# A change to a kernel

A Trainium2 kernel in Tile. Each change is traced through the code before it is run; then its result is given, and at the end why.

## The inputs

The reference program's inputs, by name, type and shape:

~~~text
x: float32 [2, 1024, 256]
ctx_1024: float32 [2, 77, 256]
L0_xattn_ln1_w: float32 [256]
L0_xattn_ln1_b: float32 [256]
L0_xattn_ln2_w: float32 [256]
L0_xattn_ln2_b: float32 [256]
L0_xattn_Wq: float32 [256, 1024]
L0_xattn_Wkv: float32 [256, 2048]
L0_xattn_Wo: float32 [1024, 256]
L0_ffn_Wr: float32 [8, 256]
L0_ffn_br: float32 [8]
L0_ffn_W1: float32 [8, 1024, 256]
L0_ffn_b1: float32 [8, 1024]
L0_ffn_W2: float32 [8, 256, 1024]
L0_ffn_b2: float32 [8, 256]
L0_ffn_gamma: float32 [256]
L0_ffn_beta: float32 [256]
L1_xattn_Wq: float32 [256, 256]
L1_xattn_bq: float32 [256]
L1_xattn_Wk: float32 [256, 256]
L1_xattn_bk: float32 [256]
L1_xattn_Wv: float32 [256, 256]
L1_xattn_bv: float32 [256]
L1_xattn_Wo: float32 [256, 256]
L1_xattn_bo: float32 [256]
L1_ffn_Wr: float32 [256, 8]
L1_ffn_router_bias: float32 [8]
L1_ffn_Wg: float32 [4, 256, 128]
L1_ffn_Wu: float32 [4, 256, 128]
L1_ffn_Wd: float32 [4, 128, 256]
L1_ffn_conv_w: float32 [4, 1, 256]
L1_ffn_conv_b: float32 [256]
~~~

## The kernel

This version passes the check below. Parts that the changes do not touch are left out, as marked.

~~~python
from contextlib import ExitStack
import concourse.bass as bass
import concourse.tile as tile
from concourse import mybir
from concourse.masks import make_identity
from concourse._compat import with_exitstack
F32 = mybir.dt.float32
I32 = mybir.dt.int32
AF = mybir.ActivationFunctionType
ALU = mybir.AluOpType
AX = mybir.AxisListType
PSUM = bass.MemoryType.PSUM
ORDERED = {mybir.EngineType.PE, mybir.EngineType.DVE, mybir.EngineType.Activation, mybir.EngineType.Pool}
P = 128
B, S, D = 2, 1024, 256
C = 77
NT = B * S // P
NBLK = 4
EPS = 1e-5
NEG = -1e30
H0, DH0 = 16, 64
NKEY = S + C
NKT = 9
KB = NKEY // 3
E0, F0 = 8, 1024
NF = F0 // P
TB = 256
# ... lines 28 to 31 left out
H1, DH1 = 16, 16
E1, EM, I1, KC = 8, 4, 128, 4
@with_exitstack
def tile_two_layers(ctx: ExitStack, tc: tile.TileContext, a: dict, out: bass.AP):
# ... lines 36 to 38 left out
    const = ctx.enter_context(tc.tile_pool(name="const", bufs=1))
    small = ctx.enter_context(tc.tile_pool(name="small", bufs=4))
    kvp = ctx.enter_context(tc.tile_pool(name="kv", bufs=1))
    lnp = ctx.enter_context(tc.tile_pool(name="ln", bufs=1))
    rp = ctx.enter_context(tc.tile_pool(name="route", bufs=2))
    ps_t = ctx.enter_context(tc.tile_pool(name="ps_t", bufs=3, space=PSUM))
    xr = const.tile([P, NT, D], F32, tag="xr", name="xr")
    for blk in range(NBLK):
        nc.sync.dma_start(out=xr[:, 4 * blk : 4 * blk + 4, :], in_=x_v[:, 4 * blk : 4 * blk + 4, :])
    ctx_sb = const.tile([C, B, D], F32, tag="ctx", name="ctx_sb")
    nc.scalar.dma_start(out=ctx_sb, in_=a["ctx_1024"].rearrange("b s d -> s b d"))
    ident = const.tile([P, P], F32, tag="ident", name="ident")
# ... lines 51 to 53 left out
    def mat(pool, name, shape, tag, src=None, q=None):
        t = pool.tile(shape, F32, tag=tag, name=tag)
        (q or nc.scalar).dma_start(out=t, in_=a[name] if src is None else src)
        return t
    def rows(pool, name, n, tag, q=None):
        return mat(pool, name, [P, n], tag, a[name].partition_broadcast(P), q)
# ... lines 60 to 77 left out
    def evac(dst, src, scale=None, to=None):
        if to is None:
            turn[0] += 1
            to = nc.scalar if turn[0] % 2 else nc.vector
        if to is nc.scalar:
            if scale is None:
                nc.scalar.copy(dst, src)
            else:
                nc.scalar.activation(dst, src, AF.Copy, scale=scale)
        elif scale is None:
            nc.vector.tensor_copy(dst, src)
        else:
            nc.vector.tensor_scalar_mul(dst, src, scale)
    def ln_measure(srcs, twice=False):
        n, rows = len(srcs), srcs[0].shape[0]
        st = small.tile([P, 4, 6], F32, tag="st", name="st")
        mv = small.tile([P, 4, 2], F32, tag="mv", name="mv")
        for i, s in enumerate(srcs):
            nc.vector.bn_stats(st[:rows, i, :], s)
            nc.vector.bn_aggr(mv[:rows, i, :], st[:rows, i, :])
        ve = small.tile([P, 4], F32, tag="ve", name="ve")
        if twice:
            nc.vector.tensor_scalar(ve[:rows, :n], mv[:rows, :n, 1], 1.0 + EPS, EPS * EPS, ALU.mult, ALU.add)
        else:
            nc.vector.tensor_scalar_add(ve[:rows, :n], mv[:rows, :n, 1], EPS)
        return mv, ve, rows, n
    def ln_power(measured):
        mv, ve, rows, n = measured
        rstd = small.tile([P, 4], F32, tag="rstd", name="rstd")
        nc.gpsimd.tensor_tensor(rstd[:rows, :n], ve[:rows, :n], neghalf[:rows, :n], ALU.pow)
        return mv, rstd
    def ln_stats(srcs, twice=False):
        return ln_power(ln_measure(srcs, twice))
    def ln_apply(dsts, srcs, stats):
        rows = srcs[0].shape[0]
        mv, rstd = stats
# ... lines 114 to 117 left out
    def layernorm(dsts, srcs):
        ln_apply(dsts, srcs, ln_stats(srcs))
# ... lines 120 to 154 left out
    w1a = {
        nm: mat(const, f"L1_xattn_W{nm}", [P, 2, D], "l1w" + nm, a[f"L1_xattn_W{nm}"].rearrange("(c p) d -> p c d", p=P))
        for nm in "kv"
# ... lines 158 to 161 left out
    tok = {}
    wts = const.tile([P, NT, 2], F32, tag="wts", name="wts")
# ... lines 164 to 188 left out
    def route(blk):
        b = blk // 2
        tiles = [4 * blk + i for i in range(4)]
        src = [xr[:, t, :] for t in tiles]
        st = {}
# ... lines 194 to 197 left out
        def values():
            if b not in tok:
                t = kvp.tile([P, 2, NKEY], F32, tag=f"kvT{b}", name=f"tok{b}")
                tok[b] = t.rearrange("p c s -> p (c s)")[:, : 8 * D].rearrange("p (t d) -> p t d", d=D)
            st["t"] = [tok[b][:, t % 8, :] for t in tiles]
            ln_apply(st["t"], src, st["s"])
        def turns():
            st["tT"] = rp.tile([P, 2, 512], F32, tag="tT", name="tT", bufs=1)
            for c in range(2):
                pt = ps_t.tile([P, 512], F32, tag="t", name="pt")
                for i in range(4):
                    nc.tensor.transpose(pt[:, i * P : (i + 1) * P], st["t"][i][:, c * P : (c + 1) * P], ident)
                evac(st["tT"][:, c, :], pt)
# ... lines 211 to 265 left out
        def weigh():
            ex = rp.tile([P, 4, E0], F32, tag="ex", name="ex")
            nc.vector.tensor_tensor(ex, st["lg"], st["m1"].unsqueeze(2).to_broadcast([P, 4, E0]), ALU.subtract)
            nc.scalar.activation(ex, ex, AF.Exp)
            nc.vector.tensor_tensor(ex, ex, st["sel"], ALU.mult)
            sm = rp.tile([P, 4], F32, tag="sm", name="sm")
            nc.vector.tensor_reduce(sm, ex, AX.X, ALU.add)
            nc.vector.reciprocal(sm, sm)
            rw = st["rw"] = rp.tile([P, 4, E0], F32, tag="rw", name="rw")
            nc.vector.tensor_tensor(rw, ex, sm.unsqueeze(2).to_broadcast([P, 4, E0]), ALU.mult)
            tmp = rp.tile([P, 4, E0], F32, tag="tmp", name="tmp")
            for k in range(2):
                nc.vector.tensor_tensor(tmp, rw, st["oh"][k], ALU.mult)
                nc.vector.tensor_reduce(wts[:, 4 * blk : 4 * blk + 4, k], tmp, AX.X, ALU.add)
        def bias():
            pt = ps_t.tile([P, 512], F32, tag="t", name="pt")
# ... lines 282 to 285 left out
            for i2 in range(0, 4, 2):
# ... lines 287 to 296 left out
                dst = tok[b][:, t0 : t0 + 2, :].rearrange("p n d -> p (n d)")
                nc.vector.tensor_tensor(dst, dst, pb, ALU.add)
        class R:
            pass
        for f in (measure, stats, values, turns, choose, place, scatter, weigh, bias):
            setattr(R, f.__name__, staticmethod(f))
        return R
    side = {}
    def side_context():
        ctxT = side["ctxT"] = lnp.tile([P, 2, B, C], F32, tag="ctxT", name="ctxT")
        for b in range(B):
            pt = ps_t.tile([P, 512], F32, tag="t", name="pt")
            for c in range(2):
                nc.tensor.transpose(pt[:, c * C : (c + 1) * C], ctx_sb[:, b, c * P : (c + 1) * P], ident[:C, :C])
            evac(ctxT[:, :, b, :], pt[:, : 2 * C].rearrange("p (c s) -> p c s", c=2))
    def side_keys():
        kT = side["kT"] = lnp.tile([P, 2, B * C], F32, tag="kT1", name="kT1")
        ps = ps_t.tile([P, 512], F32, tag="t", name="pk")
        for c in range(2):
            for ci in range(2):
                nc.tensor.matmul(
                    ps[:, c * B * C : (c + 1) * B * C],
                    w1a["k"][:, ci, c * P : (c + 1) * P],
                    side["ctxT"][:, ci, :, :].rearrange("p b s -> p (b s)"),
                    start=(ci == 0),
                    stop=(ci == 1),
                )
        for c in range(2):
            nc.scalar.activation(
                kT[:, c, :], ps[:, c * B * C : (c + 1) * B * C], AF.Identity, bias=bk1[:, c : c + 1]
            )
    def side_values():
        v1 = side["v1"] = lnp.tile([C, B, D], F32, tag="ch", name="v1")
        ps = ps_t.tile([P, 512], F32, tag="t", name="pv")
        for b in range(B):
            for ci in range(2):
                nc.tensor.matmul(
                    ps[:C, b * D : (b + 1) * D],
                    side["ctxT"][:, ci, b, :],
                    w1a["v"][:, ci, :],
                    start=(ci == 0),
                    stop=(ci == 1),
                )
        nc.vector.tensor_tensor(
            v1, ps[:C, :].rearrange("p (b d) -> p b d", b=B), bv1[:C].unsqueeze(1).to_broadcast([C, B, D]), ALU.add
        )
    def side_spread():
        hm = lnp.tile([P, 4], F32, tag="hm", name="hm")
        nc.vector.tensor_reduce(hm, ident.rearrange("p (r j k) -> p j r k", r=2, j=4), AX.XY, ALU.add)
        kbd = lnp.tile([P, 16 * C], F32, tag="xh", name="kbd")
        kbd = kbd.rearrange("p (c b j s) -> p c b j s", c=2, b=B, j=4)
        for j in range(4):
            nc.gpsimd.tensor_scalar_mul(
                kbd[:, :, :, j, :],
                side["kT"].rearrange("p c (b s) -> p c b s", b=B),
                hm[:, j : j + 1],
            )
        causal = lnp.tile([P, C], F32, tag="causal", name="causal")
        nc.gpsimd.memset(causal, 0.0)
        nc.gpsimd.affine_select(
            out=causal,
            in_=causal,
            compare_op=ALU.is_ge,
            fill=NEG,
            base=0,
# ... lines 362 to 368 stand in the diff
        wp = st.enter_context(tc.tile_pool(name="a_w", bufs=2))
        pj = st.enter_context(tc.tile_pool(name="a_pj", bufs=2))
        pb = st.enter_context(tc.tile_pool(name="a_pb", bufs=2))
        ptp = st.enter_context(tc.tile_pool(name="a_pt", bufs=1))
        ps_s = st.enter_context(tc.tile_pool(name="a_ps_s", bufs=1, space=PSUM))
        ps_v = st.enter_context(tc.tile_pool(name="a_ps_v", bufs=1, space=PSUM))
        def load_group(G):
            g = G % NG
            w = {}
            for nm, src, c0 in (
                ("q", "L0_xattn_Wq", g * GC),
                ("k", "L0_xattn_Wkv", g * GC),
                ("v", "L0_xattn_Wkv", H0 * DH0 + g * GC),
            ):
                w[nm] = wp.tile([P, 2, GC], F32, tag="w" + nm, name=f"w{nm}_{G}")
                nc.sync.dma_start(out=w[nm], in_=a[src][:, c0 : c0 + GC].rearrange("(c p) f -> p c f", p=P))
            w["o"] = wp.tile([P, 2, D], F32, tag="wo", name=f"wo_{G}")
            nc.sync.dma_start(
                out=w["o"], in_=a["L0_xattn_Wo"][g * GC : (g + 1) * GC, :].rearrange("(c p) d -> p c d", p=P)
# ... lines 388 to 390 left out
        def latents(blk):
            b, off = blk // 2, (blk % 2) * 512
            src = [xr[:, 4 * blk + i, :] for i in range(4)]
            st = {}
            def measure():
                st["m"] = ln_measure(src, twice=True)
            def stats():
                st["s"] = ln_power(st["m"])
            def values():
                xh = lnp.tile([P, 16 * C], F32, tag="xh", name="xh")
                st["x"] = xh[:, : 4 * D].rearrange("p (i d) -> p i d", i=4)
                ln_apply([st["x"][:, i, :] for i in range(4)], src, st["s"])
            def turns():
                for c in range(2):
                    pt = ps_t.tile([P, 512], F32, tag="t", name="pt")
                    for i in range(4):
                        nc.tensor.transpose(pt[:, i * P : (i + 1) * P], st["x"][:, i, c * P : (c + 1) * P], ident)
                    dst = kvT[b][:, c, off : off + 512]
                    if c:
                        nc.scalar.activation(dst, pt, AF.Identity, bias=ln2b[:, c : c + 1], scale=ln2w[:, c : c + 1])
                    else:
                        nc.vector.tensor_scalar(dst, pt, ln2w[:, c : c + 1], ln2b[:, c : c + 1], ALU.mult, ALU.add)
            return measure, stats, values, turns
        def contexts():
            src = [ctx_sb[:, b, :] for b in range(B)]
            stats = ln_stats(src)
            ch = lnp.tile([C, B, D], F32, tag="ch", name="ch")
            yield
            ln_apply([ch[:, b, :] for b in range(B)], src, stats)
            for b in range(B):
                for c in range(2):
                    pt = ps_t.tile([P, 512], F32, tag="t", name="pt")
                    nc.tensor.transpose(pt[:, :C], ch[:, b, c * P : (c + 1) * P], ident[:C, :C])
                    nc.vector.tensor_scalar(
                        kvT[b][:, c, S:NKEY], pt[:, :C], ln1w[:, c : c + 1], ln1b[:, c : c + 1], ALU.mult, ALU.add
# ... lines 426 to 429 left out
        def v_part(G, k2):
# ... lines 431 to 434 left out
            ps = ps_t.tile([P, 512], F32, tag="t", name="pv")
# ... lines 436 to 448 left out
        QK = (("q", 0, 512), ("k", 0, 512), ("k", 512, 1024), ("k", 1024, NKEY), ("q", 512, 1024))
        def qk_part(pair, n):
# ... lines 451 to 454 left out
                    pj.tile([P, S], F32, tag="qT", name="qT"),
                    pj.tile([P, NKEY], F32, tag="kT", name="kT"),
                )
            nm, n0, n1 = QK[n]
            dst = qk_of[pair][nm == "k"]
            ps = ps_t.tile([P, 512], F32, tag="t", name="pqk")
# ... lines 461 to 469 left out
        def out_part(G, t2):
            b = G // NG
            oT, wo = oT_of[G], groups[G]["o"]
            ps = ps_t.tile([P, 512], F32, tag="t", name="py")
# ... lines 474 to 482 left out
            dst = xr[:, b * 8 + t2 : b * 8 + t2 + 2, :].rearrange("p n d -> p (n d)")
# ... lines 484 to 486 left out
        def begin(u):
# ... lines 488 to 492 left out
            U.nm = pb.tile([P, 2, 8], F32, tag="nm", name="nm")
# ... lines 494 to 496 left out
        def context_scores(U):
# ... lines 498 to 508 left out
            for j in range(2):
                src = sbs[j][:, : 4 * C].rearrange("p (t s) -> p t s", t=4)
                nb = U.nm[:, 1, 4 * j : 4 * j + 4]
# ... lines 512 to 519 left out
        def score(U, t):
            q0 = U.qb * 512 + t * P
            sc = [ps_s.tile([P, S], F32, tag=f"s{j}", name=f"sc{j}") for j in range(2)]
            for n in range(2):
                for j in range(2):
                    nc.tensor.matmul(
                        sc[j][:, n * 512 : (n + 1) * 512],
                        U.qT[j * DH0 : (j + 1) * DH0, q0 : q0 + P],
                        U.kT[j * DH0 : (j + 1) * DH0, n * 512 : (n + 1) * 512],
                        start=True,
                        stop=True,
                    )
            U.pa[t] = pp.tile([P, 2, S], F32, tag="pa", name="pa")
            for j in range(2):
                r = 4 * j + t
                nc.vector.tensor_reduce(U.nm[:, 0, r : r + 1], sc[j], AX.X, ALU.max, negate=True)
                nc.scalar.activation(
                    U.pa[t][:, j, :], sc[j], AF.Exp, bias=U.nm[:, 0, r : r + 1], accum_out=U.l[:, 0, r : r + 1]
                )
# ... lines 539 to 562 left out
        def turn_tile(U, t, k0):
            if t == 0 and k0 == 0:
                U.pT = [ptp.tile([P, NKT, 512], F32, tag=f"pT{j}", name=f"pT{j}") for j in range(2)]
            for j in range(2):
                ps = ps_t.tile([P, 512], F32, tag="t", name="ptr")
# ... lines 568 to 572 left out
                evac(
                    U.pT[j][:, k0 : k0 + 4, t * P : (t + 1) * P],
                    ps.rearrange("p (n q) -> p n q", n=4),
                    to=(nc.scalar, nc.vector)[j],
                )
        def turn_context(U):
            for j in range(2):
                ps = ps_t.tile([P, 512], F32, tag="t", name="ptr")
# ... lines 581 to 583 left out
        def attend(U, kts):
            G, p = U.pair // 2, U.pair % 2
            v = v_of[G]
            if kts[0] == 0:
                U.po = ps_v.tile([P, 512], F32, tag="o", name="po")
            for kt in kts:
                r = krows(kt)
                for j in range(2):
                    h0 = (2 * p + j) * DH0
                    nc.tensor.matmul(
                        U.po[j * DH0 : (j + 1) * DH0, :],
                        v[:r, kt, h0 : h0 + DH0],
                        U.pT[j][:r, kt, :],
                        start=(kt == 0),
                        stop=(kt == NKT - 1),
                    )
            if kts[-1] == NKT - 1:
                if p == 0 and U.qb == 0:
                    oT_of[G] = pj.tile([P, 2, S], F32, tag="oT", name=f"oT_{G}", bufs=1)
                evac(oT_of[G][:, p, U.qb * 512 : (U.qb + 1) * 512], U.po)
        NPAIR, NU = 2 * B * NG, 4 * B * NG
        routes = [route(blk) for blk in range(NBLK)]
        with tc.manual_schedule(engines=ORDERED):
            fill, late = {}, {}
# ... lines 608 to 636 left out
            for G in range(B * NG):
                items = [lambda G=G, k2=k2: v_part(G, k2) for k2 in range(0, NKT, 2)]
# ... lines 639 to 662 left out
            for n in range(NCLEAR):
                fill.setdefault((2 + n // 4, n % 4), []).append(lambda n=n: clear(n))
            prev = None
            for u in range(NU):
                U = begin(u)
                if u % 4 == 0 and u // 4 + 1 < B * NG:
                    groups[u // 4 + 1] = load_group(u // 4 + 1)
                for t in range(4):
                    if prev is not None and t > 0:
                        turn_tile(prev, t, 0)
                    score(U, t)
                    if prev is None and t == 0:
                        context_scores(U)
                    if prev is not None:
                        if t == 0:
                            context_scores(U)
                            if prev.before is not None:
                                attend(prev.before, range(3, NKT))
# ... lines 681 to 684 left out
                        if t == 3:
                            attend(prev, range(3))
                    if t == 1:
                        sums_context(U)
                    if t == 3:
                        join(U)
                        for it in late.pop(u, []):
                            it()
                        combine(U, u == NU - 1)
                        if prev is not None:
                            turn_context(prev)
                    for it in fill.pop((u, t), []):
                        it()
                    if prev is not None and t > 0:
# ... lines 699 to 701 left out
            assert not late and not fill, (late, fill)
            r, G = routes[2], B * NG - 1
            attend(prev.before, range(3, NKT))
# ... lines 705 to 711 left out
            turn_tile(prev, 1, 4)
            r.values()
            scale_context(prev)
            turn_tile(prev, 2, 0)
            turn_tile(prev, 2, 4)
            turn_context(prev)
            r.turns()
            turn_tile(prev, 3, 0)
            turn_tile(prev, 3, 4)
            r.choose()
            attend(prev, range(4))
            r.place()
            attend(prev, range(4, NKT))
            for i in range(2):
                r.scatter(i)
            out_part(G, 4)
            out_part(G, 6)
            routes[3].measure()
            routes[3].stats()
            for i in range(2, 4):
# ... lines 732 to 745 stand in the diff
    rb1 = rows(lw, "L1_ffn_router_bias", E1, "rb1")
    wg1 = mat(lw, "wg", [P, EM, 2, I1], "wg1", a["L1_ffn_Wg"].rearrange("e (c p) i -> p e c i", p=P))
    wu1 = mat(lw, "wu", [P, EM, 2, I1], "wu1", a["L1_ffn_Wu"].rearrange("e (c p) i -> p e c i", p=P))
# ... lines 749 to 755 stand in the diff
        ps_h = st.enter_context(tc.tile_pool(name="b_ps_h", bufs=3, space=PSUM, reuse_waits="tile"))
        ps_o = st.enter_context(tc.tile_pool(name="b_ps_o", bufs=2, space=PSUM, reuse_waits="tile"))
        def table():
            pn = ps_t.tile([P, 512], F32, tag="t", name="pn")
            nc.tensor.matmul(pn[:, :E0], ones, run[:, NBLK, 0, :], start=True, stop=True)
            n8 = rp.tile([1, E0], F32, tag="n8", name="n8")
            nc.vector.tensor_copy(n8, pn[:1, :E0])
            m8 = rp.tile([1, E0, NK], F32, tag="m8", name="m8")
            nc.vector.tensor_tensor(
                m8,
                n8.unsqueeze(2).to_broadcast([1, E0, NK]),
                kblk[:1].unsqueeze(1).to_broadcast([1, E0, NK]),
                ALU.is_gt,
            )
            more = rp.tile([1, E0], F32, tag="more", name="more")
            nc.vector.tensor_reduce(more, m8, AX.X, ALU.add)
            cum = rp.tile([1, E0], F32, tag="cum", name="cum")
            nc.vector.tensor_copy(cum, more)
            for e in range(1, E0):
                nc.vector.tensor_tensor(cum[:, e : e + 1], cum[:, e - 1 : e], more[:, e : e + 1], ALU.add)
            le = rp.tile([1, NX, E0], F32, tag="le", name="le")
            nc.vector.tensor_tensor(
                le,
                cum.unsqueeze(1).to_broadcast([1, NX, E0]),
                slot[:1].unsqueeze(2).to_broadcast([1, NX, E0]),
# ... lines 781 to 783 left out
            nc.vector.tensor_reduce(ex[:, 0, :], le, AX.X, ALU.add)
            nc.vector.tensor_tensor(le, le, more.unsqueeze(1).to_broadcast([1, NX, E0]), ALU.mult)
            off = rp.tile([1, NX], F32, tag="off", name="off")
            nc.vector.tensor_reduce(off, le, AX.X, ALU.add)
            nc.vector.tensor_tensor(off, slot[:1], off, ALU.subtract)
            used = rp.tile([1, NX], F32, tag="used", name="used")
            nc.vector.tensor_tensor(used, slot[:1], cum[:, E0 - 1 : E0].to_broadcast([1, NX]), ALU.is_lt)
            nc.vector.tensor_scalar(off, off, 1.0, float(TB), ALU.add, ALU.mult)
            nc.vector.tensor_tensor(off, off, used, ALU.mult)
            nc.vector.scalar_tensor_tensor(ex[:, 1, :], ex[:, 0, :], float(CAP), off, ALU.mult, ALU.add)
# ... lines 794 to 798 left out
        def fetch(s):
            if s < E0:
                e, r0 = s, s * CAP
                w1, w2 = experts.pop(s)
# ... lines 803 to 811 left out
            xs = xp.tile([P, TB // P, D], F32, tag="xs", name="xs")
            src = tab_x[r0 : r0 + TB, :] if s < E0 else tab_x[bass.ds(r0, TB), :]
            nc.sync.dma_start(out=xs, in_=src.rearrange("(n p) d -> p n d", p=P))
            pt = ps_t.tile([P, 512], F32, tag="t", name="px")
            for c in range(2):
                for n in range(TB // P):
                    nc.tensor.transpose(
                        pt[:, c * TB + n * P : c * TB + (n + 1) * P], xs[:, n, c * P : (c + 1) * P], ident
                    )
            xT = xp.tile([P, 2, TB], F32, tag="xT", name="xT")
            evac(xT.rearrange("p c q -> p (c q)"), pt)
            return w1, w2, bs, xT
        def up(w1, bs, xT):
            hT = hp.tile([P, NF, TB], F32, tag="hT", name="hT")
            for f2 in range(0, NF, 2):
                ps = ps_h.tile([P, 512], F32, tag="h", name="ph")
                for n in range(2):
                    f = f2 + n
                    for c in range(2):
                        nc.tensor.matmul(
                            ps[:, n * TB : (n + 1) * TB],
# ... lines 833 to 837 left out
                for n in range(2):
                    f = f2 + n
                    src = ps[:, n * TB : (n + 1) * TB]
                    if f2 % 4:
                        nc.scalar.activation(hT[:, f, :], src, AF.Relu, bias=bs[:, f : f + 1])
                    else:
                        nc.vector.tensor_scalar(hT[:, f, :], src, bs[:, f : f + 1], 0.0, ALU.add, ALU.max)
            return hT
        def down(s, w2, hT):
            ps = ps_o.tile([P, 512], F32, tag="o", name="po")
            for i in range(TB // P):
                for f in range(NF):
                    nc.tensor.matmul(
                        ps[:, i * D : (i + 1) * D],
                        hT[:, f, i * P : (i + 1) * P],
                        w2[:, f, :],
                        start=(f == 0),
                        stop=(f == NF - 1),
                    )
            y = yp.tile([P, TB // P, D], F32, tag="y", name="y")
            evac(y.rearrange("p n d -> p (n d)"), ps)
            r0 = where.pop(s)
            dst = tab_y[r0 : r0 + TB, :] if s < E0 else tab_y[bass.ds(r0, TB), :]
            nc.sync.dma_start(out=dst.rearrange("(n p) d -> p n d", p=P), in_=y)
        for blk in range(3, NBLK):
            r = routes[blk]
            r.choose()
            r.place()
# ... lines 866 to 872 stand in the diff
        nxt = fetch(0)
        prev = None
        for s in range(NSLOT):
            w1, w2, bs, xT = nxt
            hT = up(w1, bs, xT)
            if s + 2 < E0:
                experts[s + 2] = load_expert(s + 2)
            if s + 1 < NSLOT:
                nxt = fetch(s + 1)
            if prev is not None:
                down(*prev)
            prev = (s, w2, hT)
            if s % 2 == 0 and s // 2 < NBLK:
# ... lines 886 to 896 stand in the diff
                    out=y,
                    out_offset=None,
# ... lines 899 to 1021 stand in the diff
        rp = st.enter_context(tc.tile_pool(name="d_r", bufs=2, reuse_waits="tile"))
        ps_g = st.enter_context(tc.tile_pool(name="d_ps_g", bufs=2, space=PSUM, reuse_waits="tile"))
        ps_o = st.enter_context(tc.tile_pool(name="d_ps_o", bufs=1, space=PSUM, reuse_waits="tile"))
        dg = one.tile([P, 2, KC, P], F32, tag="dg", name="dg")
        for c in range(2):
            for k in range(KC):
                nc.vector.tensor_scalar_mul(dg[:, c, k, :], ident, cw1[:, c * KC + k : c * KC + k + 1])
        hT = []
        for b in range(B):
            t = one.tile([P, 2, KC - 1 + S], F32, tag=f"hT{b}", name=f"hT{b}")
            for c in range(2):
                nc.gpsimd.memset(t[:, c, : KC - 1], 0.0)
            hT.append(t)
        def prepare2(blk):
            b, off = blk // 2, KC - 1 + (blk % 2) * 512
            tiles = [4 * blk + i for i in range(4)]
            h = wk.tile([P, 4, D], F32, tag="h", name="h")
            layernorm([h[:, i, :] for i in range(4)], [xr[:, t, :] for t in tiles])
            for t in tiles:
                nc.gpsimd.tensor_tensor(xr[:, t, :], xr[:, t, :], cb1, ALU.add)
            for c in range(2):
                pt = ps_t.tile([P, 512], F32, tag="t", name="pt")
                for i in range(4):
                    nc.tensor.transpose(pt[:, i * P : (i + 1) * P], h[:, i, c * P : (c + 1) * P], ident)
                evac(hT[b][:, c, off : off + 512], pt)
            pl = ps_t.tile([P, 512], F32, tag="t", name="pl")
            for i in range(4):
                for c in range(2):
                    nc.tensor.matmul(
                        pl[:, i * E1 : (i + 1) * E1],
                        hT[b][:, c, off + i * P : off + (i + 1) * P],
# ... lines 1053 to 1059 left out
            nc.vector.tensor_tensor(sb, sg, rb1.unsqueeze(1).to_broadcast([P, 4, E1]), ALU.add)
# ... lines 1061 to 1063 left out
            nc.vector.tensor_tensor(sel, sel, sg, ALU.mult)
            sm = rp.tile([P, 4], F32, tag="sm", name="sm")
            nc.vector.tensor_reduce(sm, sel, AX.X, ALU.add)
            nc.vector.tensor_scalar_add(sm, sm, 1e-9)
            nc.vector.reciprocal(sm, sm)
            cw = rp.tile([P, 4, E1], F32, tag="cw", name="cw")
            nc.vector.tensor_tensor(cw, sel, sm.unsqueeze(2).to_broadcast([P, 4, E1]), ALU.mult)
            for i, t in enumerate(tiles):
                nc.vector.scalar_tensor_tensor(
                    xr[:, t, :], h[:, i, :], cw[:, i, EM : EM + 1], xr[:, t, :], ALU.mult, ALU.add
                )
                nc.vector.scalar_tensor_tensor(
                    xr[:, t, :], h[:, i, :], cw[:, i, EM + 2 : EM + 3], xr[:, t, :], ALU.mult, ALU.add
                )
                nc.vector.tensor_scalar(h[:, i, :], h[:, i, :], 0.0, cw[:, i, EM + 3 : EM + 4], ALU.max, ALU.mult)
                nc.gpsimd.tensor_tensor(xr[:, t, :], xr[:, t, :], h[:, i, :], ALU.add)
            return cw
        def mlp(blk):
            b, off = blk // 2, KC - 1 + (blk % 2) * 512
            hid = wk.tile([P, EM, 512], F32, tag="hid", name="hid")
            for e in range(EM):
                pg = ps_g.tile([P, 512], F32, tag="g", name="pg")
                pu = ps_g.tile([P, 512], F32, tag="u", name="pu")
                for w, ps in ((wg1, pg), (wu1, pu)):
# ... lines 1088 to 1091 left out
                sl = wk.tile([P, 512], F32, tag="sl", name="sl")
# ... lines 1093 to 1133 left out
        for blk in range(NBLK):
# ... lines 1135 to 1186 left out
~~~

## The check

Each version is built for the chip and then run in the instruction-level simulator with its race detector on. The run must end, and the outputs must be finite and agree with the reference within bounds. A version can fail by a data race, a semaphore race, a deadlock, NaN or inf, wrong values, a read of memory that it has not written, or a refusal by the build. The simulator fills memory that was never written with NaN and refuses most reads of bytes that still belong to an earlier tile. Tile gives a tile its slot at its first write; tiles of one tag take their slots in the order in which the code first writes them, while other ready work may be reordered; a deadlock over slots is found when the kernel is built.

## Change 1, to the kernel above

~~~diff
--- before.py
+++ after.py
@@ -362,7 +362,17 @@
             pattern=[[-1, C]],
             channel_multiplier=1,
         )
-        return kbd, side["v1"], causal
+        nc.gpsimd.tensor_scalar_mul(bq1, bq1, 0.25)
+        v1p = lw.tile([C, B, H1, 32], F32, tag="v1p", name="v1p")
+        nc.gpsimd.memset(v1p, 0.0)
+        nc.gpsimd.memset(v1p[:, :, :, DH1 : DH1 + 1], 1.0)
+        nc.gpsimd.tensor_copy(v1p[:, :, :, :DH1], side["v1"].rearrange("s b (h d) -> s b h d", h=H1))
+        spread = lw.tile([P, 4, 32], F32, tag="spread", name="spread")
+        for i in range(4):
+            nc.gpsimd.tensor_copy(
+                spread[:, i, :], ident[:, 32 * i + DH1 : 32 * i + DH1 + 1].to_broadcast([P, 32])
+            )
+        return kbd, v1p, spread.rearrange("p i m -> p (i m)"), causal
     NG, GC = 4, H0 * DH0 // 4
     with ExitStack() as st:
         pp = st.enter_context(tc.tile_pool(name="a_p", bufs=5))
@@ -732,14 +742,19 @@
                 r.scatter(i)
             routes[3].values()
             routes[3].turns()
-    fw = ctx.enter_context(tc.tile_pool(name="fw", bufs=2, reuse_waits="tile"))
+    moe = ExitStack()
+    fw = moe.enter_context(tc.tile_pool(name="fw", bufs=2, reuse_waits="tile"))
     experts = {e: load_expert(e) for e in range(2)}
-    lw = ctx.enter_context(tc.tile_pool(name="lw", bufs=1, reuse_waits="tile"))
+    lw = ctx.enter_context(tc.tile_pool(name="lw", bufs=1, side="right", reuse_waits="tile"))
     b1 = mat(lw, "L0_ffn_b1", [P, E0 * NF], "b1")
-    for nm in "qo":
-        w1a[nm] = mat(lw, f"L1_xattn_W{nm}", [P, 2, D], "l1w" + nm, a[f"L1_xattn_W{nm}"].rearrange("(c p) d -> p c d", p=P))
+    w1a["q"] = mat(lw, "L1_xattn_Wq", [P, 2, D], "l1wq", a["L1_xattn_Wq"].rearrange("(c p) d -> p c d", p=P))
+    woP = lw.tile([P, 4, D], F32, tag="woP", name="woP")
+    nc.gpsimd.memset(woP, 0.0)
+    wo_v = a["L1_xattn_Wo"].rearrange("(n i d) o -> i d n o", i=4, d=DH1)
+    for i in range(4):
+        nc.scalar.dma_start(out=woP[32 * i : 32 * i + DH1, :, :], in_=wo_v[i])
+    nc.scalar.dma_start(out=woP[DH1 : DH1 + 1, 0, :], in_=a["L1_xattn_bo"].unsqueeze(0))
     bq1 = mat(lw, "L1_xattn_bq", [P, 2], "bq1")
-    bo1 = rows(lw, "L1_xattn_bo", D, "bo1")
     gamma = rows(lw, "L0_ffn_gamma", D, "gamma")
     beta = rows(lw, "L0_ffn_beta", D, "beta")
     wr1 = mat(lw, "L1_ffn_Wr", [P, 2, E1], "wr1", a["L1_ffn_Wr"].rearrange("(c p) e -> p c e", p=P))
@@ -749,7 +764,7 @@
     wd1 = mat(lw, "wd", [P, EM, D], "wd1", a["L1_ffn_Wd"].rearrange("e i d -> i e d"))
     cw1 = mat(lw, "cw", [P, 2 * KC], "cw1", a["L1_ffn_conv_w"])
     cb1 = rows(lw, "L1_ffn_conv_b", D, "cb1")
-    with ExitStack() as st:
+    with moe as st:
         xp = st.enter_context(tc.tile_pool(name="b_x", bufs=3, reuse_waits="tile"))
         hp = st.enter_context(tc.tile_pool(name="b_h", bufs=2, reuse_waits="tile"))
         yp = st.enter_context(tc.tile_pool(name="b_y", bufs=2, reuse_waits="tile"))
@@ -866,7 +881,7 @@
             for i in range(4):
                 r.scatter(i)
         ei = table()
-        kbd, v1, causal = side_spread()
+        kbd, v1p, spread, causal = side_spread()
         for blk in range(2, NBLK):
             routes[blk].weigh()
             routes[blk].bias()
@@ -886,11 +901,14 @@
                 for t in range(4 * (s // 2), 4 * (s // 2) + 4):
                     nc.gpsimd.tensor_tensor(xr[:, t, :], xr[:, t, :], beta, ALU.add)
         down(*prev)
-    gp = ctx.enter_context(tc.tile_pool(name="b_g", bufs=4, reuse_waits="tile"))
-    def collect(blk):
-        tiles = [4 * blk + i for i in range(4)]
-        acc = [tok[t // 8][:, t % 8, :] for t in tiles]
-        for i, t in enumerate(tiles):
+    with ExitStack() as st:
+        gp = st.enter_context(tc.tile_pool(name="b_g", bufs=16, reuse_waits="tile"))
+        wk = st.enter_context(tc.tile_pool(name="c_wk", bufs=1, reuse_waits="tile"))
+        ps_s = st.enter_context(tc.tile_pool(name="c_ps_s", bufs=2, space=PSUM, reuse_waits="tile"))
+        ps_v = st.enter_context(tc.tile_pool(name="c_ps_v", bufs=1, space=PSUM, reuse_waits="tile"))
+        got, stat = {}, {}
+        def gather(t):
+            got[t] = []
             for k in range(2):
                 y = gp.tile([P, D], F32, tag="yt", name="yt")
                 nc.gpsimd.indirect_dma_start(
@@ -899,123 +917,231 @@
                     in_=tab_y[:, :],
                     in_offset=bass.IndirectOffsetOnAxis(ap=pos[:, t, k : k + 1], axis=0),
                 )
-                nc.vector.scalar_tensor_tensor(acc[i], y, wts[:, t, k : k + 1], acc[i], ALU.mult, ALU.add)
-        mv, rstd = ln_stats(acc)
-        for i, t in enumerate(tiles):
-            nc.vector.scalar_tensor_tensor(acc[i], acc[i], mv[:, i, 0:1], gamma, ALU.subtract, ALU.mult)
+                got[t].append(y)
+        def acc(t):
+            return tok[t // 8][:, t % 8, :]
+        def weigh(t):
+            for k, y in enumerate(got.pop(t)):
+                nc.vector.scalar_tensor_tensor(acc(t), y, wts[:, t, k : k + 1], acc(t), ALU.mult, ALU.add)
+        def measure0(ts):
+            stat[0, ts[0]] = ln_measure([acc(t) for t in ts])
+        def measure1(ts):
+            stat[1, ts[0]] = ln_measure([xr[:, t, :] for t in ts])
+        def power(n, ts):
+            stat[n, ts[0]] = ln_power(stat[n, ts[0]])
+        def apply0(ts):
+            mv, rstd = stat.pop((0, ts[0]))
+            for i, t in enumerate(ts):
+                nc.vector.scalar_tensor_tensor(acc(t), acc(t), mv[:, i, 0:1], gamma, ALU.subtract, ALU.mult)
+                nc.vector.scalar_tensor_tensor(
+                    xr[:, t, :], acc(t), rstd[:, i : i + 1], xr[:, t, :], ALU.mult, ALU.add
+                )
+        h_of, hT_of, qT_of, pr_of, pT_of, raw_of, aT_of = {}, {}, {}, {}, {}, {}, {}
+        def shift(ts):
+            mv, rstd = stat[1, ts[0]]
+            nb = small.tile([P, 4], F32, tag="nb", name="nb")
             nc.vector.scalar_tensor_tensor(
-                xr[:, t, :], acc[i], rstd[:, i : i + 1], xr[:, t, :], ALU.mult, ALU.add
+                nb[:, : len(ts)], mv[:, : len(ts), 0], -1.0, rstd[:, : len(ts)], ALU.mult, ALU.mult
             )
-    with ExitStack() as st:
-        wk = st.enter_context(tc.tile_pool(name="c_wk", bufs=2, reuse_waits="tile"))
-        ps_s = st.enter_context(tc.tile_pool(name="c_ps_s", bufs=2, space=PSUM, reuse_waits="tile"))
-        ps_v = st.enter_context(tc.tile_pool(name="c_ps_v", bufs=1, space=PSUM, reuse_waits="tile"))
-        def prepare1(blk):
-            tiles = [4 * blk + i for i in range(4)]
-            h = wk.tile([P, 4, D], F32, tag="h", name="h")
-            layernorm([h[:, i, :] for i in range(4)], [xr[:, t, :] for t in tiles])
-            for t in tiles:
-                nc.gpsimd.tensor_tensor(xr[:, t, :], xr[:, t, :], bo1, ALU.add)
-            hT = wk.tile([P, 2, 512], F32, tag="hT", name="hT")
+            stat[1, ts[0]] = nb, rstd
+        def values(ts):
+            nb, rstd = stat.pop((1, ts[0]))
+            blk = ts[0] // 4
+            if ts[0] % 4 == 0:
+                h_of[blk] = wk.tile([P, 4, D], F32, tag="h", name="h")
+            for i, t in enumerate(ts):
+                nc.scalar.activation(
+                    h_of[blk][:, t % 4, :],
+                    xr[:, t, :],
+                    AF.Identity,
+                    bias=nb[:, i : i + 1],
+                    scale=rstd[:, i : i + 1],
+                )
+        def turns(blk, i0=0, i1=4):
+            if i0 == 0:
+                hT_of[blk] = wk.tile([P, 2, 512], F32, tag="hT", name="hT")
             for c in range(2):
                 pt = ps_t.tile([P, 512], F32, tag="t", name="pt")
-                for i in range(4):
-                    nc.tensor.transpose(pt[:, i * P : (i + 1) * P], h[:, i, c * P : (c + 1) * P], ident)
-                evac(hT[:, c, :], pt)
-            qT = wk.tile([P, 2, 512], F32, tag="qT", name="qT")
-            for c in range(2):
-                ps = ps_t.tile([P, 512], F32, tag="t", name="pq")
-                for ci in range(2):
-                    nc.tensor.matmul(
-                        ps, w1a["q"][:, ci, c * P : (c + 1) * P], hT[:, ci, :], start=(ci == 0), stop=(ci == 1)
-                    )
-                nc.vector.tensor_scalar(qT[:, c, :], ps, bq1[:, c : c + 1], 0.25, ALU.add, ALU.mult)
-            return qT
-        def scores1(t, c, qT):
-            b, i = t // 8, t % 4
+                for i in range(i0, i1):
+                    nc.tensor.transpose(pt[:, i * P : (i + 1) * P], h_of[blk][:, i, c * P : (c + 1) * P], ident)
+                evac(
+                    hT_of[blk][:, c, i0 * P : i1 * P], pt[:, i0 * P : i1 * P], to=(nc.scalar, nc.vector)[c]
+                )
+        def query(blk, c, i0=0, i1=4):
+            if i0 == 0:
+                qT_of[blk, c] = wk.tile([P, 512], F32, tag=f"qT{c}", name=f"qT{c}")
+            ps = ps_t.tile([P, 512], F32, tag="t", name="pq")
+            sl = slice(i0 * P, i1 * P)
+            for ci in range(2):
+                nc.tensor.matmul(
+                    ps[:, sl],
+                    w1a["q"][:, ci, c * P : (c + 1) * P],
+                    hT_of[blk][:, ci, sl],
+                    start=(ci == 0),
+                    stop=(ci == 1),
+                )
+            nc.scalar.activation(qT_of[blk, c][:, sl], ps[:, sl], AF.Identity, bias=bq1[:, c : c + 1], scale=0.25)
+        def score(n):
+            blk, c, i = n // 8, n // 4 % 2, n % 4
+            t, b = 4 * blk + i, blk // 2
             sc = ps_s.tile([P, 2, 512], F32, tag="s", name="sc")
             for g in range(2):
                 nc.tensor.matmul(
                     sc[:, g, : 4 * C],
-                    qT[g * 64 : (g + 1) * 64, c, i * P : (i + 1) * P],
+                    qT_of[blk, c][g * 64 : (g + 1) * 64, i * P : (i + 1) * P],
                     kbd[g * 64 : (g + 1) * 64, c, b, :, :].rearrange("p j s -> p (j s)"),
                     start=True,
                     stop=True,
                 )
-            pr = wk.tile([P, 8, C], F32, tag="pr", name="pr", bufs=3)
+            pr = pr_of[n] = wk.tile([P, 8, C], F32, tag="pr", name="pr", bufs=3)
             mx = small.tile([P, 8], F32, tag="mx", name="mx")
-            src = [sc[:, g, : 4 * C].rearrange("p (j s) -> p j s", j=4) for g in range(2)]
+            src = sc[:, :, : 4 * C].rearrange("p g (j s) -> p g j s", j=4)
+            dst = pr.rearrange("p (g j) s -> p g j s", g=2)
             if t % 8 == 0:
                 for g in range(2):
-                    dst = pr[:, 4 * g : 4 * g + 4, :]
-                    nc.vector.tensor_tensor(dst, src[g], causal.unsqueeze(1).to_broadcast([P, 4, C]), ALU.add)
-                src = [pr[:, 4 * g : 4 * g + 4, :] for g in range(2)]
-            for g in range(2):
-                m = mx[:, 4 * g : 4 * g + 4]
-                nc.vector.tensor_reduce(m, src[g], AX.X, ALU.max)
-                nc.vector.tensor_tensor(
-                    pr[:, 4 * g : 4 * g + 4, :], src[g], m.unsqueeze(2).to_broadcast([P, 4, C]), ALU.subtract
-                )
+                    nc.vector.tensor_tensor(
+                        dst[:, g], src[:, g], causal.unsqueeze(1).to_broadcast([P, 4, C]), ALU.add
+                    )
+                src = dst
+            m = mx.rearrange("p (g j) -> p g j", g=2)
+            nc.vector.tensor_reduce(m, src, AX.X, ALU.max)
+            nc.vector.tensor_tensor(dst, src, m.unsqueeze(3).to_broadcast([P, 2, 4, C]), ALU.subtract)
             nc.scalar.activation(pr, pr, AF.Exp)
-            return pr
-        attn_of = {}
-        def attend1(t, c, pr):
-            b = t // 8
-            if c == 0:
-                attn_of[t] = (
-                    ps_v.tile([P, D], F32, tag="o", name="pav"),
-                    small.tile([P, 16], F32, tag="s16", name="s16"),
-                )
-            pav, s16 = attn_of[t]
-            nc.vector.tensor_reduce(s16[:, 8 * c : 8 * c + 8], pr, AX.X, ALU.add)
-            pT = wk.tile([C, 8, P], F32, tag="pT", name="pT")
+        def turn_slot(n):
+            blk, c, i = n // 8, n // 4 % 2, n % 4
+            if i == 0:
+                pT_of[blk, c] = wk.tile([C, 8, 512], F32, tag=f"pT{c}", name=f"pT{c}")
+            pr = pr_of.pop(n)
             for g in range(2):
                 ps = ps_t.tile([P, 512], F32, tag="t", name="ptr")
                 for j in range(4):
                     nc.tensor.transpose(ps[:C, j * P : (j + 1) * P], pr[:, 4 * g + j, :], ident)
-                nc.scalar.copy(pT[:, 4 * g : 4 * g + 4, :].rearrange("p j q -> p (j q)"), ps[:C, :])
-            for j in range(8):
-                h0 = (8 * c + j) * DH1
+                nc.scalar.copy(
+                    pT_of[blk, c][:, 4 * g : 4 * g + 4, i * P : (i + 1) * P],
+                    ps[:C, :].rearrange("p (j q) -> p j q", j=4),
+                )
+        def attend(blk, c, g):
+            o = ps_v.tile([P, 512], F32, tag="o", name="o")
+            for i in range(4):
                 nc.tensor.matmul(
-                    pav[:, h0 : h0 + DH1], pT[:, j, :], v1[:, b, h0 : h0 + DH1], start=True, stop=True
-                )
-            if c == 0:
-                return
-            nc.vector.reciprocal(s16, s16)
-            at = wk.tile([P, D], F32, tag="at", name="at")
-            nc.vector.tensor_tensor(
-                at.rearrange("p (h d) -> p h d", h=H1),
-                pav.rearrange("p (h d) -> p h d", h=H1),
-                s16.unsqueeze(2).to_broadcast([P, H1, DH1]),
-                ALU.mult,
-            )
-            pt = ps_t.tile([P, 512], F32, tag="t", name="pt")
-            for ci in range(2):
-                nc.tensor.transpose(pt[:, ci * P : (ci + 1) * P], at[:, ci * P : (ci + 1) * P], ident)
-            aT = wk.tile([P, 2 * P], F32, tag="aT", name="aT")
-            nc.scalar.copy(aT, pt[:, : 2 * P])
+                    o[32 * i : 32 * i + 32, :],
+                    v1p[:, blk // 2, 8 * c + 4 * g + i, :],
+                    pT_of[blk, c][:, 4 * g + i, :],
+                    start=True,
+                    stop=True,
+                )
+            raw = raw_of[blk, c, g] = wk.tile([P, 512], F32, tag="raw", name="raw", bufs=3)
+            nc.scalar.copy(raw, o)
+        def divide(blk, c, g):
+            ps = ps_t.tile([P, 512], F32, tag="t", name="bc")
+            raw = raw_of.pop((blk, c, g))
+            nc.tensor.matmul(ps, spread, raw, start=True, stop=True)
+            rc = wk.tile([P, 512], F32, tag="rc", name="rc", bufs=2)
+            nc.vector.reciprocal(rc, ps)
+            if c == 0 and g == 0:
+                aT_of[blk] = wk.tile([P, 4, 512], F32, tag="aT", name="aT", bufs=2)
+            nc.gpsimd.tensor_tensor(aT_of[blk][:, 2 * c + g, :], raw, rc, ALU.mult)
+        def project(blk, i):
+            t = 4 * blk + i
             py = ps_t.tile([P, 512], F32, tag="t", name="py")
-            for ci in range(2):
+            for n in range(4):
                 nc.tensor.matmul(
-                    py[:, :D], aT[:, ci * P : (ci + 1) * P], w1a["o"][:, ci, :], start=(ci == 0), stop=(ci == 1)
+                    py[:, :D], aT_of[blk][:, n, i * P : (i + 1) * P], woP[:, n, :], start=(n == 0), stop=(n == 3)
                 )
             nc.vector.tensor_tensor(xr[:, t, :], xr[:, t, :], py[:, :D], ALU.add)
-        collect(0)
-        prev = None
-        qT_of = {0: prepare1(0)}
-        for blk in range(NBLK):
-            if blk + 1 < NBLK:
-                collect(blk + 1)
+        with tc.manual_schedule(engines=ORDERED):
+            fill = {}
+            def at(n, f, *args):
+                fill.setdefault(n, []).append((f, args))
+            def collected(ts, n):
+                for i, t in enumerate(ts):
+                    at(n + (i + 1) // 2, weigh, t)
+                at(n + 2, measure0, ts)
+                at(n + 2, power, 0, ts)
+                at(n + 3, apply0, ts)
+            def tiles(blk):
+                return tuple(range(4 * blk, 4 * blk + 4))
+            for blk in range(NBLK):
+                n = 8 * blk
+                p = blk - 1
+                if blk:
+                    at(n, attend, p, 0, 1)
+                    at(n, divide, p, 0, 0)
+                    at(n + 1, attend, p, 1, 0)
+                    at(n + 1, divide, p, 0, 1)
+                    at(n + 2, attend, p, 1, 1)
+                    at(n + 2, divide, p, 1, 0)
+                    at(n + 3, divide, p, 1, 1)
+                    for i in range(4):
+                        at(n + 4 + i, project, p, i)
+                at(n + 3, query, blk, 1)
+                if blk + 1 < NBLK:
+                    at(n + 3, measure1, tiles(blk + 1))
+                    at(n + 3, power, 1, tiles(blk + 1))
+                    at(n + 4, shift, tiles(blk + 1))
+                    at(n + 4, values, tiles(blk + 1))
+                    at(n + 5, turns, blk + 1)
+                at(n + 6, attend, blk, 0, 0)
+                if blk + 1 < NBLK:
+                    at(n + 7, query, blk + 1, 0)
+            h0, h1 = (0, 1), (2, 3)
+            for t in range(4):
+                gather(t)
+            for t in h0:
+                weigh(t)
+            measure0(h0)
+            power(0, h0)
+            for t in h1:
+                weigh(t)
+            measure0(h1)
+            apply0(h0)
+            measure1(h0)
+            power(1, h0)
+            power(0, h1)
+            shift(h0)
+            values(h0)
+            apply0(h1)
+            measure1(h1)
+            power(1, h1)
+            for t in tiles(1):
+                gather(t)
+            turns(0, 0, 2)
+            query(0, 0, 0, 2)
+            at(0, shift, h1)
+            at(0, values, h1)
+            at(0, turns, 0, 2, 4)
+            at(1, query, 0, 0, 2, 4)
+            early = {}
+            for t in tiles(1):
+                early.setdefault(t % 4 // 2, []).append((weigh, (t,)))
+            early[1] += [(measure0, (tiles(1),)), (power, (0, tiles(1)))]
+            early[2] = [(apply0, (tiles(1),))]
+            for n, fs in early.items():
+                fill.setdefault(n, []).extend(fs)
+            for t in tiles(2):
+                at(t % 4, gather, t)
+            collected(tiles(2), 4)
+            for t in tiles(3):
+                at(8 + t % 4, gather, t)
+            collected(tiles(3), 12)
+            for n in range(8 * NBLK):
+                score(n)
+                for f, args in fill.pop(n, []):
+                    f(*args)
+                if n >= 2:
+                    turn_slot(n - 2)
+            p = NBLK - 1
+            attend(p, 0, 1)
+            turn_slot(8 * NBLK - 2)
+            divide(p, 0, 0)
+            turn_slot(8 * NBLK - 1)
+            divide(p, 0, 1)
+            for g in range(2):
+                attend(p, 1, g)
+                divide(p, 1, g)
             for i in range(4):
-                if i == 2 and blk + 1 < NBLK:
-                    qT_of[blk + 1] = prepare1(blk + 1)
-                for c in range(2):
-                    t = 4 * blk + i
-                    pr = scores1(t, c, qT_of[blk])
-                    if prev is not None:
-                        attend1(*prev)
-                    prev = (t, c, pr)
-        attend1(*prev)
+                project(p, i)
+            assert not fill, fill
     with ExitStack() as st:
         one = st.enter_context(tc.tile_pool(name="d_one", bufs=1, reuse_waits="tile"))
         wk = st.enter_context(tc.tile_pool(name="d_wk", bufs=2, reuse_waits="tile"))
~~~

### Trace

1. Hunks in order.
- `side_spread` scales `bq1` in place and fills `v1p` [77,2,16,32] and `spread` [128,4,32], both in pool `lw`. It now returns four values.
- `fw` moves to the stack `moe`. `lw` goes to `side="right"`. `woP` [128,4,256] replaces `l1wo` and `bo1`.
- `with moe as st` closes `fw` together with the expert pools, and the call of `side_spread` unpacks four values.
- `collect` becomes `gather`, `weigh`, `measure0`, `power`, `apply0`. Tag `yt` now has 16 buffers, in a scoped pool.
- Layer-1 attention is rewritten as `shift`, `values`, `turns`, `query`, `score`, `turn_slot`, `attend`, `divide`, `project`. Its tags are `h`, `hT`, `qT0/1`, `pr` (3), `pT0/1` (1), `raw` (3), `rc` (2) and `aT` (2), with PSUM tags `s` (2 bufs of 2 banks), `o` (1) and `t` (3).
- A `manual_schedule` with the dict `fill` fixes the order on PE, DVE, Activation and Pool.

2. Is the bias scaled correctly? The old form was (ps + bq1)*0.25. The new one is `AF.Identity, bias=bq1[:, c : c + 1], scale=0.25` with `bq1` already multiplied by 0.25. The Trainium skill's ScalarE page states func(scale*in + bias), which gives 0.25*ps + 0.25*bq1. `side_spread` is called once, so the factor is applied once. Closed.

3. Do the padded heads line up? `attend` places head 8c+4g+i at partitions 32i..32i+31. With n = 2c+g the head is 4n+i. `wo_v` is "(n i d) o -> i d n o", so `woP[32i+d, n]` holds row (4n+i)*16+d, which agrees.

Column 16 of each `v1p` head is 1.0, so row 32i+16 of `o` is the softmax sum. `spread[p, 32i+m]` is 1 only for p = 32i+16, so `divide` broadcasts that sum over its 32 rows. After the multiply row 16 is 1, and `woP[16, 0, :]` holds the output bias, which is added once. The other padding rows of `woP` come from the memset to 0.0. The memset precedes the DMAs on the same tile, and Tile orders overlapping writes. Closed.

4. Are the new operands legal? The Pool instructions in `side_spread` and `divide` take `ident`, `side["v1"]`, `raw` and `rc`, all in SBUF. `nc.vector.reciprocal(rc, ps)` reads one PSUM input. The matmul outputs start at partitions 0, 32, 64 and 96, each within one 2 KiB bank. The groups with `start=True` lie in different quadrants of `o`, which the skill's PSUM page calls independent. Banks: 2*2 for `s`, 1 for `o` and 3 for `t` make 8. Closed.

5. Can the gathers block Pool? Tiles 0-3 and 4-7 take 8+8 = 16 `yt` slots. Tiles 8-11 are gathered at n = 0..3, after the prologue's `weigh(0..3)` has freed eight. Tiles 12-15 are gathered at n = 8..11. By then tiles 4-7 have been weighed at n = 0 and 1 and tiles 8-11 at n = 4, 5, 5, 6. Closed.

6. Does the LayerNorm chain run in order? For block 1, `weigh` comes at n = 0 and 1, `measure0` at 1, `apply0` at 2, `measure1` at 3, `values` at 4, `turns` at 5 and `query(1,0)` at 7. `score(8)` follows. For block 2, `apply0` is at 7 and `measure1` at 11; for block 3, 15 and 19. Block 0 halves: `turns(0,0,2)` and `query(0,0,0,2)` precede `score(0)`; `turns(0,2,4)` runs at n = 0 and `query(0,0,2,4)` at n = 1, before `score(2)` reads columns 256-383. `query(0,1)` at n = 3 precedes `score(4)`. Closed.

7. Are three `pr` slots enough? When `score(n)` writes, n-1 and n-2 are live. `turn_slot(n-3)` ran at the end of iteration n-1. Three suffice. `qT0` of block 1 is first written at n = 7, after `score(3)`, its predecessor's last reader. `raw` holds at most two live tiles plus one. No slot cycle shows here.

8. Who fills `pT` before `attend` reads it? The main loop runs `score(n)`, then the fills of n, and only then `turn_slot(n - 2)`.

For block 0, c = 0, the slots 0..3 are written in iterations 2..5. `attend(0,0,0)` is a fill of n = 6, after `turn_slot(3)`. `attend(0,0,1)` is a fill of n = 8. Both find all 512 columns written.

For c = 1 the slots are 4..7. `turn_slot(4)` runs in iteration 6 and takes the `pT1` slot, `turn_slot(5)` in iteration 7, `turn_slot(6)` in iteration 8, and `turn_slot(7)` at the end of iteration 9. Slot 7 has i = 7%4 = 3, so it writes columns 384-511.

`at(n + 1, attend, p, 1, 0)` with blk = 1 gives n = 8 and p = 0, hence a fill of iteration 9. That fill runs before `turn_slot(7)` of the same iteration. Its matmul has the operand `pT_of[blk, c][:, 4 * g + i, :]`, all 512 columns. So columns 384-511 of heads 0..3 in `pT1` are read before any instruction writes them in that tile.

9. Could anything reverse that order? The block is under `manual_schedule(engines=ORDERED)`, which lists PE, and the code order itself puts the read first. The dependency that Tile would draw is the later copy waiting for this read, not the read waiting for the copy. No memset fills `pT1`, and `turn_slot(4)` to `turn_slot(6)` write only columns 0-383. The slot is the first one of tag `pT1` in pool `c_wk`, so these bytes are either never written or left by an earlier pool's tile.

10. Does it recur, and does the tail share it? For p = 1, `turn_slot(15)` runs at the end of iteration 17 and `attend(1,1,0)` in the fills of 17: the same fault. `attend(p,1,1)` at n+2 is late enough. In the tail `turn_slot(30)` and `turn_slot(31)` precede `attend(3,1,g)`, so block 3 is right. The schedule misses by one position within the iteration.

11. Remaining places. `project` for p runs at n+4..n+7, after `divide(p,1,1)` at n+3, so `aT` is complete. The SBUF total cannot be formed, because lines of `const` and the expert loaders are left out. How the builder treats `side="right"` is not printed; `lw` outlives `moe`, and the separate side fits that.

12. Weighing. Steps 2 to 7 close. The fault of step 8 is certain on every schedule: at n = 9 the PE reads 128 columns of `pT1` that belong to the new tile but have not been written in it. Wrong values or NaN would follow from the same read, yet the check refuses the read itself. The forecast is a read of unwritten or stale memory.

Verdict before the run: it reads memory that it has not written, or goes out of bounds (chance of passing: 4 in 100).

### Result

The version read memory that it had not written, or went out of bounds.

~~~text
RuntimeError: Attempt to read data for sbuf tensor pT1_10868 (id: 841) accessed memory that's potentially conflicting with
  - hT_10303 (line 840, id: 754)
~~~

## Trying a fix

Step 8 found this fault. The message's `pT1_10868` is the tile of `turn_slot(4)` in tag `pT1`; `hT_10303` at line 840, id 754, is an expert's `hT` whose bytes columns 384-511 still hold. `at(n + 1, attend, p, 1, 0)` must follow the turn of slot 8p+7, so it belongs at `n + 2`.

~~~diff
--- before.py
+++ after.py
@@ -1068,6 +1068,6 @@
                     at(n, attend, p, 0, 1)
                     at(n, divide, p, 0, 0)
-                    at(n + 1, attend, p, 1, 0)
                     at(n + 1, divide, p, 0, 1)
+                    at(n + 2, attend, p, 1, 0)
                     at(n + 2, attend, p, 1, 1)
                     at(n + 2, divide, p, 1, 0)
~~~

`attend(p, 1, 0)` now runs in iterations 10, 18 and 26, after `turn_slot` of 7, 15 and 23, and still before `attend(p, 1, 1)` and `divide(p, 1, 0)`. The next `pT1` tile starts only in iteration 14, 22 or 30. At most two `raw` tiles are live out of three, and the one `o` slot is freed by its copy. Nothing printed forms a slot cycle. What remains is a value or race fault hidden behind the first stop. Chance of passing: 89 in 100.

The patched version passed the check.

The run confirms that the patch cures the fault; the patched version was not run on a chip. The moved fill now follows `turn_slot` of slot 8p+7 by one iteration, somewhat later than needed, and both `attend` calls for c = 1 stand together at `n + 2`. Calling the first right after `turn_slot` of slot 8p+7, at the end of iteration `n + 1`, would by the code mend it too. The rest of the change stays.

## Why change 1 failed

The deciding rule is the check's own: most reads of bytes that still belong to an earlier tile are refused, this matmul's among them. That the read comes too early follows from the code.

Before the change, `attend1` copied all eight heads of its own `pT` and then multiplied them in the same call, so no fill could come between the copies and the matmuls.

A chip would be harmed (not run): the code multiplies stale data into heads 8 to 11 for those 128 queries and projects the result into `xr`.

The trace in hindsight. The forecast was right. Step 8 decided it by setting the fills of iteration 9 against `turn_slot(7)` at its end, and it holds. Step 10 stops at p = 1, but p = 2 has the same order: the fills of 25 run before `turn_slot(23)`; no run shows either. Step 9 left two origins open, "either never written or left by an earlier pool's tile"; the message shows the second. Step 11 left the SBUF total (left-out lines) and the builder's treatment of `side="right"` open; the patched version keeps both, which settles them for the build.

To carry over. When software-pipelined work is moved into a table of per-iteration fills, check for each consumer that the last write of the part of its tile that it reads comes before it in the code, by iteration and, where both fall in one iteration, by their order within it.
